# A change to a kernel

A Trainium2 kernel in raw Bass. Each change is traced through the code before it is run; then its result is given, and at the end why.

## The inputs

From the reference program:

~~~python
kernel_name = 'mk_seq_postln_d4_jaxref_r8_7db9e2'
~~~

The reference program's inputs, by name, type and shape:

~~~text
L0_attn_x: float32 [16, 256, 128]
L0_attn_wq_w: float32 [128, 128]
L0_attn_wq_b: float32 [128]
L0_attn_wk_w: float32 [128, 128]
L0_attn_wk_b: float32 [128]
L0_attn_wv_w: float32 [128, 128]
L0_attn_wv_b: float32 [128]
L0_attn_wo_w: float32 [128, 128]
L0_attn_wo_b: float32 [128]
L0_ffn_gate_w: float32 [128, 8]
L0_ffn_gate_b: float32 [8]
L0_ffn_w1: float32 [8, 128, 512]
L0_ffn_b1: float32 [8, 512]
L0_ffn_w2: float32 [8, 512, 128]
L0_ffn_b2: float32 [8, 128]
L1_attn_W_q: float32 [128, 128]
L1_attn_W_dkv: float32 [128, 32]
L1_attn_W_uk: float32 [32, 128]
L1_attn_W_uv: float32 [32, 128]
L1_attn_W_o: float32 [128, 128]
L1_attn_ln_gamma: float32 [32]
L1_attn_ln_beta: float32 [32]
L1_ffn_W_r: float32 [128, 128]
L1_ffn_W_k: float32 [128, 128]
L1_ffn_W_v: float32 [128, 128]
L1_ffn_mu_r: float32 [128]
L1_ffn_mu_k: float32 [128]
L2_attn_bv_q: float32 [16, 8]
L2_attn_bv_k: float32 [16, 8]
L2_attn_bv_v: float32 [16, 8]
L2_ffn_Wg: float32 [128, 8]
L2_ffn_W1: float32 [8, 128, 256]
L2_ffn_b1: float32 [8, 256]
L2_ffn_W2: float32 [8, 256, 128]
L2_ffn_b2: float32 [8, 128]
L3_attn_w_qkv: float32 [384, 128]
L3_attn_b_qkv: float32 [384]
L3_attn_w_o: float32 [128, 128]
L3_attn_b_o: float32 [128]
L3_ffn_W1: float32 [128, 512]
L3_ffn_b1: float32 [512]
L3_ffn_W2: float32 [512, 128]
L3_ffn_b2: float32 [128]
~~~

## The kernel

This version passes the check below. Parts that the changes do not touch are left out, as marked.

~~~python
from contextlib import ExitStack
import numpy as np
import concourse.bass as bass
from concourse import mybir
F32 = mybir.dt.float32
F32R = mybir.dt.float32r
BF16 = mybir.dt.bfloat16
ALU = mybir.AluOpType
ACT = mybir.ActivationFunctionType
AX = mybir.AxisListType
P = 128
B = 16
T = 2
# ... lines 14 to 25 left out
EARLY = 14
# ... lines 27 to 65 left out
        self.S = ctx.enter_context(nc.psum_tensor("S", [P, 2, 2, 512], F32))
# ... lines 67 to 347 left out
        def out_transposes(s, has_front, last=False):
# ... lines 349 to 366 left out
        def output(s, par, last=False):
# ... lines 368 to 736 left out
                    dve.wait_ge(e["add"].sem, e["add"].at(s - 1))
# ... lines 738 to 757 left out
                   .then_inc(e["add"].sem, 1)
                dve.wait_ge(e["add"].sem, e["add"].at(s))
# ... lines 760 to 833 left out
class SoftAttention:
    def __init__(self, c, name, kind, layer, w, select):
# ... lines 836 to 843 left out
        self.experts_after = self.experts_first = None
# ... lines 845 to 847 left out
        self.first, self.last = -3, B
# ... lines 849 to 852 left out
    def pool(self, pool):
# ... lines 854 to 859 left out
            pool.tensor_tensor(c.xres[:], c.X[:, s], w["bo2"][:].unsqueeze(1).broadcast_to((P, T, P)), ALU.add)\
                .then_inc(e["xres"].sem, 1)
        def causal(s, n):
            pool.wait_ge(e["probs"].sem, e["probs"].at(s, n + 1))
            if n % 3 < 2:
                block = c.probs[:, n].rearrange("p b (g t) q -> p (b g) t q", t=T)[:, :, 0, :]
                heads = G
            else:
                block, heads = c.probs[:, n].rearrange("p b g q -> p (b g) q"), 2 * G
            pool.affine_select(block, block, [[0, heads], [1, P]], ALU.is_ge, 0.0, base=0, channel_multiplier=-1)\
                .then_inc(e["sel"].sem, 1)
        def latent_rows(s):
            pool.wait_ge(e["lmv"].sem, e["lmv"].at(s))
            pool.tensor_tensor(w["lve"][:], w["lmv"][:, :, 1], c.eps[:], ALU.add).then_inc(e["lve"].sem, 1)
            pool.wait_ge(e["lve"].sem, e["lve"].at(s))
            pool.tensor_tensor(w["lrstd"][:], w["lve"][:], c.minus_half[:], ALU.pow).then_inc(e["lrstd"].sem, 1)
            pool.wait_ge(e["lrstd"].sem, e["lrstd"].at(s))
            if s > 0:
                pool.wait_ge(e["latt_ps"].sem, e["latt_ps"].at(s - 1))
            for t in range(T):
                pool.tensor_scalar(w["z"][:, t, 0:LAT], w["lat"][:, t, :], w["lmv"][:, t, 0:1], w["lrstd"][:, t:t + 1],
                                   ALU.subtract, ALU.mult).then_inc(e["z"].sem, 1)
        def norm(s):
            norm_rstd(c, e, pool, s)
            pool.wait_ge(e["rstd"].sem, e["rstd"].at(s))
            for t in range(T):
                pool.tensor_scalar(c.X[:, s, t, :], c.res[:, t, :], c.mv[:, t, 0:1], c.rstd[:, t:t + 1],
                                   ALU.subtract, ALU.mult).then_inc(e["x"].sem, 1)
        for k in range(self.first, self.last + 1):
            for j in range(6):
                if self.select and self.live(k):
                    causal(k, j)
                if j == 0 and self.experts_first and k < 0:
                    self.experts_first.pool_gathers(pool, k + 3)
                if j == 0 and self.live(k - 1):
                    residual_rows(k - 1)
# ... lines 896 to 903 stand in the diff
    def pe(self, pe):
        c, e, w, latent = self.c, self.e, self.w, self.kind == "latent"
        def fold():
            if latent:
                for n, weight in enumerate((w["uk"][:, 0, :], w["uk"][:, 1, :], w["uv"][:])):
                    mm = pe.matmul(c.O[:, 1, n:n + 1], weight, w["betac"][:], start=True, stop=True)
                mm.then_inc(self.fold_ps, 1)
                pe.wait_ge(self.fold, 5)
            else:
                pe.wait_ge(self.fold, 1)
            pe.matmul(c.O[:, 1, P:2 * P], w["column"][:], w["wo"][:], start=True, stop=True).then_inc(self.fold_ps, 1)
            pe.wait_ge(self.fold, self.folds)
        def x_transposes(s):
            if s == 2 and self.rest:
                pe.wait_ge(self.rest[0], self.rest[1])
            if latent:
                bank = c.O[:, 1]
                first = self.experts_first.e["x"]
                pe.wait_ge(first.sem, first.at(s))
                if s > 0:
                    pe.wait_ge(e["v"].sem, e["v"].at(s - 1))
            else:
                bank = c.A[:, 0]
                if s > 0:
                    pe.wait_ge(e["ks"].sem, e["ks"].at(s - 1))
            for t in range(T):
                mm = pe.transpose(bank[:, t * P:(t + 1) * P], c.X[:, s, t, :], c.ident[:])
            mm.then_inc(e["xt_ps"].sem, 1)
        def latent_rows(s):
            pe.wait_ge(e["xt"].sem, e["xt"].at(s))
            for t in range(T):
                mm = pe.matmul(c.O[:, 1, t * LAT:(t + 1) * LAT], c.xT[:, t * P:(t + 1) * P], w["dkv"][:], start=True, stop=True)
            mm.then_inc(e["lat_ps"].sem, 1)
        def latent_transposes(s):
            pe.wait_ge(e["z"].sem, e["z"].at(s))
            if s > 0:
# ... lines 940 to 1083 left out
            mm.then_inc(e["out_ps"].sem, 1)
        fold()
        for k in range(self.first, self.last + 1):
            for j in range(6):
                s, n = self.pass1_of(k, j)
                if self.live(s):
                    pass1(s, n)
                if self.live(k):
                    pass2(k, j)
                if j == 0:
                    if self.live(k + 2):
                        values(k + 2)
                    if self.live(k - 1):
                        weighted(k - 1, 1)
                elif j == 1:
                    if self.live(k - 1):
                        out_transposes(k - 1)
                    if latent and self.live(k + 3):
                        x_transposes(k + 3)
                        latent_rows(k + 3)
                elif j == 2:
                    if self.live(k - 1):
                        ctx_transposes(k - 1)
                    if self.live(k + 2):
                        stack(k + 2, 0)
                elif j == 3:
                    if self.live(k - 1):
                        output(k - 1)
                    if self.live(k + 2):
                        stack(k + 2, 1)
                elif j == 4:
                    if self.live(k):
                        weighted(k, 0)
                    if self.live(k + 3):
                        (latent_transposes if latent else x_transposes)(k + 3)
                else:
                    if self.live(k + 3):
# ... lines 1121 to 1128 stand in the diff
            act.wait_ge(e["xt_ps"].sem, e["xt_ps"].at(s))
            if s > 0:
                act.wait_ge(e["proj_ps"].sem, e["proj_ps"].at(s - 1))
                if not latent:
                    act.wait_ge(e["v_ps"].sem, e["v_ps"].at(s - 1))
            act.copy(c.xT[:], c.O[:, 1, 0:L] if latent else c.A[:, 0, 0:L]).then_inc(e["xt"].sem, 1)
        def latent_copy(s):
            act.wait_ge(e["lat_ps"].sem, e["lat_ps"].at(s))
            if s > 0:
                act.wait_ge(e["z"].sem, e["z"].at(s - 1))
            act.copy(w["lat"][:].rearrange("p t i -> p (t i)"), c.O[:, 1, 0:T * LAT]).then_inc(e["latc"].sem, 1)
        def latent_T_copy(s):
            act.wait_ge(e["latt_ps"].sem, e["latt_ps"].at(s))
            if s > 0:
                act.wait_ge(e["proj_ps"].sem, e["proj_ps"].at(s - 1))
                act.wait_ge(e["v_ps"].sem, e["v_ps"].at(s - 1))
            act.copy(w["latT"][:], c.A[:, 0, 0:L]).then_inc(e["latt"].sem, 1)
        def v_copy(s):
            act.wait_ge(e["v_ps"].sem, e["v_ps"].at(s))
            if s >= 3:
                act.wait_ge(e["pv"].sem, e["pv"].at(s - 3))
            act.copy(c.V[:, s % 3, :, :, 0:HD], c.O[:, 1, 0:L].rearrange("p (t h d) -> p t h d", t=T, d=HD))\
                .then_inc(e["v"].sem, 1)
        def round_hi(s):
            act.wait_ge(e["rot"].sem, e["rot"].at(s))
            if s > 0:
                act.wait_ge(e["kst_ps"].sem, e["kst_ps"].at(s - 1))
                act.wait_ge(e["lo"].sem, e["lo"].at(s - 1))
            act.copy(c.hi[:], c.rot[:]).then_inc(e["hi"].sem, 1)
        def q_copy(s):
            act.wait_ge(e["qst_ps"].sem, e["qst_ps"].at(s))
            if s >= 2:
                act.wait_ge(e["qm"].sem, e["qm"].at(s - 2))
            act.copy(c.QS[:, s % 2].rearrange("p g l -> p (g l)"), c.A[:].rearrange("p b n -> p (b n)")).then_inc(e["qs"].sem, 1)
        def k_copy(s):
            act.wait_ge(e["kst_ps"].sem, e["kst_ps"].at(s))
# ... lines 1165 to 1173 left out
                .then_inc(e["probs"].sem, 1)
        def o_copy(s, pr):
            act.wait_ge(e["pv"].sem, e["pv"].at(s, pr + 1))
            if s > 0:
                act.wait_ge(e["ctx_ps"].sem, e["ctx_ps"].at(s - 1))
            act.copy(c.OT[:, 2 * pr:2 * pr + 2].rearrange("p r l -> p (r l)"), c.O[:, 0]).then_inc(e["ot"].sem, 1)
        def ctx_copy(s):
            act.wait_ge(e["ctxt_ps"].sem, e["ctxt_ps"].at(s))
            if s > 0:
                act.wait_ge(e["out_ps"].sem, e["out_ps"].at(s - 1))
            act.copy(c.ctxT[:], c.O[:, 1, 0:L]).then_inc(e["ctxt"].sem, 1)
        for k in range(self.first, self.last + 1):
            for j in range(6):
                if j == 1 and self.live(k - 1):
                    o_copy(k - 1, 1)
                if self.live(k):
                    weights(k, j)
                if j == 0:
                    if self.live(k + 2):
                        v_copy(k + 2)
                elif j == 1:
                    if self.live(k + 2):
                        round_hi(k + 2)
                    if latent and self.live(k + 3):
                        x_copy(k + 3)
                        latent_copy(k + 3)
                elif j == 2:
                    if self.live(k - 1):
                        ctx_copy(k - 1)
                    if self.live(k + 2):
                        q_copy(k + 2)
                elif j == 3:
                    if self.live(k + 2):
                        k_copy(k + 2)
                elif j == 4:
                    if self.live(k):
# ... lines 1210 to 1221 stand in the diff
            if latent:
                dve.memset(w["z"][:], 0.0).then_inc(self.fold, 1)
                dve.tensor_scalar(w["ukf"][0:LAT].rearrange("p s d -> p (s d)"), w["uk"][:].rearrange("p s d -> p (s d)"),
                                  w["gammac"][:], None, ALU.mult).then_inc(self.fold, 1)
                dve.tensor_scalar(w["uvf"][0:LAT], w["uv"][:], w["gammac"][:], None, ALU.mult).then_inc(self.fold, 1)
                dve.wait_ge(self.fold_ps, 1)
                dve.tensor_copy(w["bqk"][:, :, 1], c.O[:, 1, 0:2]).then_inc(self.fold, 1)
                dve.tensor_scalar(w["column"][:], c.ones[:], c.O[:, 1, 2:3], None, ALU.mult).then_inc(self.fold, 1)
                dve.wait_ge(self.fold_ps, 2)
                dve.tensor_copy(w["bo2"][:], c.O[:, 1, P:2 * P]).then_inc(self.fold, 1)
            else:
                dve.tensor_scalar(w["column"][:], c.ones[:], w["bvc"][:], None, ALU.mult).then_inc(self.fold, 1)
                dve.wait_ge(self.fold_ps, 1)
                dve.tensor_tensor(w["bo2"][:], c.O[:, 1, P:2 * P], w["bo"][:], ALU.add).then_inc(self.fold, 1)
            dve.wait_ge(self.fold, self.folds)
        def latent_stats(s):
            dve.wait_ge(e["latc"].sem, e["latc"].at(s))
            for t in range(T):
                dve.bn_stats(w["lstats"][:, t, :], w["lat"][:, t, :]).then_inc(e["lbn"].sem, 1)
            if s > 0:
                dve.wait_ge(e["z"].sem, e["z"].at(s - 1))
            for t in range(T):
                dve.wait_ge(e["lbn"].sem, e["lbn"].at(s, t + 1))
                dve.bn_aggr(w["lmv"][:, t, :], w["lstats"][:, t, :]).then_inc(e["lmv"].sem, 1)
        def products(s, sw):
            if sw == 0 and s > 0:
                dve.wait_ge(e["rot"].sem, e["rot"].at(s - 1))
            dve.wait_ge(e["proj_ps"].sem, e["proj_ps"].at(s, sw + 1))
            for j in range(2):
                dve.scalar_tensor_tensor(c.t12[:, sw, j, :], c.A[:, sw, j * L:(j + 1) * L], w["bqk"][:, sw, j:j + 1],
                                         c.trig[:, self.layer, sw, :], ALU.add, ALU.mult).then_inc(e["t12"].sem, 1)
        def rotate(s):
            dve.wait_ge(e["t12"].sem, e["t12"].at(s))
            if s > 0:
                dve.wait_ge(e["lo"].sem, e["lo"].at(s - 1))
                dve.wait_ge(e["hi"].sem, e["hi"].at(s - 1))
# ... lines 1258 to 1301 left out
                out = c.ctx_sb[:, t, :].rearrange("p (g r d) -> p r g d", g=G, r=G)
                dve.tensor_tensor(out, sums, c.rinv[:, t].unsqueeze(3).broadcast_to((P, G, G, HD)), ALU.mult)\
                    .then_inc(e["ctx"].sem, 1)
        def residual(s):
            dve.wait_ge(e["out_ps"].sem, e["out_ps"].at(s))
            dve.wait_ge(e["xres"].sem, e["xres"].at(s))
            if s > 0:
                dve.wait_ge(e["x"].sem, e["x"].at(s - 1))
            dve.tensor_tensor(c.res[:], c.O[:, 1, 0:L].rearrange("p (t d) -> p t d", t=T), c.xres[:], ALU.add)\
                .then_inc(e["res"].sem, 1)
            norm_stats(c, e, dve, s)
        fold()
        for k in range(self.first, self.last + 1):
            for j in range(6):
                s, n = self.pass1_of(k, j)
                if self.live(s):
                    row_max(s, n)
                if j == 0:
                    if self.live(k + 2):
                        products(k + 2, 1)
                        rotate(k + 2)
                elif j == 1:
                    if self.live(k + 2):
                        round_lo(k + 2)
                    if self.live(k - 1):
                        context(k - 1)
                elif j == 2:
                    if latent and self.live(k + 3):
                        latent_stats(k + 3)
                elif j == 3:
                    if self.live(k - 1):
                        residual(k - 1)
                elif j == 4:
                    if self.live(k + 1):
                        max_columns(k + 1)
                else:
                    if self.live(k + 1):
# ... lines 1339 to 1346 stand in the diff
                    self.experts_first.dve_feed(dve, k + 4)
class ChannelMix:
    def __init__(self, c, name, w):
        self.c, self.w = c, w
        self.e = c.events(zero=1, xin=1, xt_ps=1, xt=1, mixed=2, xk=1, xr=1, k_ps=1, relu=1, act=1,
                          r_ps=1, v_ps=1, gate=1, gated=1, xres=1, **LN_EVENTS)
    def banks(self, par):
        c = self.c
        return [c.S[:, 0, 0], c.S[:, 0, 1], c.S[:, 1, 0], c.S[:, 1, 1]] if par else \
               [c.A[:, 0], c.A[:, 1], c.O[:, 0], c.O[:, 1]]
    def pool(self, pool):
        c, e = self.c, self.e
        def tail(s, par):
            if begun(s - 1):
                count = held(pool, e["res"].at(s - 1))
                pool.wait_ge(c.made, 1)
                pool.wait_ge(e["res"].sem, count)
            pool.tensor_copy(c.xres[:], c.X[:, s]).then_inc(e["xres"].sem, 1)
            norm_rstd(c, e, pool, s)
        def step(k, par, has_tail, has_front):
            if has_tail:
                tail(k - 1, 1 - par)
        pipeline(pool, lambda s, par: None, step, tail)
    def pe(self, pe):
        c, e, w = self.c, self.e, self.w
        def front(s, par):
            pe.wait_ge(e["xin"].sem, e["xin"].at(s))
            if begun(s - 2):
                pe.wait_ge(e["xt"].sem, e["xt"].at(s - 2))
            for t in range(T):
                mm = pe.transpose(self.banks(par)[0][:, t * P:(t + 1) * P], c.xin[:, par, t, :], c.ident[:])
            mm.then_inc(e["xt_ps"].sem, 1)
        def middle(s, par):
            xT, k, r, v = self.banks(par)
            pe.wait_ge(e["xk"].sem, e["xk"].at(s))
            if begun(s - 2):
                pe.wait_ge(e["relu"].sem, e["relu"].at(s - 2))
            pe.matmul(k[:, 0:L], w["wk"][:], w["xk"][:, par], start=True, stop=True).then_inc(e["k_ps"].sem, 1)
            pe.wait_ge(e["xr"].sem, e["xr"].at(s))
            if begun(s - 2):
                pe.wait_ge(e["gate"].sem, e["gate"].at(s - 2))
# ... lines 1388 to 1405 left out
    def act(self, act):
# ... lines 1407 to 1418 left out
        def middle(s, par):
# ... lines 1420 to 1430 left out
            act.activation(w["tanh"][:, par], self.banks(par)[2][:, 0:L], ACT.Tanh, scale=0.5).then_inc(e["gate"].sem, 1)
# ... lines 1432 to 1436 left out
    def dve(self, dve):
# ... lines 1438 to 1458 left out
        def tail(s, par):
            dve.wait_ge(e["v_ps"].sem, e["v_ps"].at(s))
            dve.wait_ge(e["gate"].sem, e["gate"].at(s))
# ... lines 1462 to 1740 left out
class Experts:
    def __init__(self, c, name, layer, w):
# ... lines 1743 to 1747 left out
        self.e = c.events(xin=1, xt_ps=1, xt=1, lg_ps=1, d=1, ex=1, gate=self.NG, sc=1, z=T, z_ps=1, zT=1,
# ... lines 1749 to 1798 left out
    def pe(self, pe):
        c, e, w, NJ = self.c, self.e, self.w, self.NJ
        def front(s, par, n):
# ... lines 1802 to 1809 left out
            elif n == 1:
# ... lines 1811 to 1814 left out
                for t in range(T):
                    mm = pe.matmul(c.A[:, 1, t * NE:(t + 1) * NE], xT[:, t * P:(t + 1) * P], w["gate"][:],
# ... lines 1817 to 1937 left out
    def dve(self, dve):
# ... lines 1939 to 1941 left out
        def gate(s, par, part):
            n = (0, 2, 5, 9, 13, 17)[part]
            def link(ins):
                nonlocal n
                n += 1
                ins.then_inc(e["gate"].sem, 1)
                count = held(dve, e["gate"].at(s, n))
                dve.wait_ge(c.made, 1)
                dve.wait_ge(e["gate"].sem, count)
# ... lines 1951 to 2055 left out
        def front(s, par):
            for part in range(6):
                gate(s, par, part)
            low(s, par)
            start_sum(s)
        def step(k, par, has_tail, has_front):
            for x in range(NE):
                if self.ND:
                    relu(k, x)
                if has_front and 2 <= x <= 6:
                    gate(k + 1, 1 - par, x - 2)
                if x > 0:
                    add(k, par, x - 1)
                if has_front and x == 6:
                    gate(k + 1, 1 - par, 5)
# ... lines 2071 to 2079 left out
class Routed:
# ... lines 2081 to 2083 left out
    def __init__(self, c, name, layer, w):
# ... lines 2085 to 2088 left out
        self.NT = (B * L + NE * (self.SLOTS - 1)) // self.SLOTS
        self.e = c.events(**{"res": 1, "bn": 2, "mv": 2, "ve": 2, "rstd": 1, "nmr": 1, "x": 2})
        names = ("xt_ps", "xt", "lg", "gate", "ex", "rank_ps", "za", "scat", "tx_ps", "hi", "lo", "whi", "wlo",
                 "w2c", "h_ps", "ha", "hd", "y_ps", "yg", "out0", "out1", "got0", "got1", "got2", "got3")
        self.s = {n: c.sem(f"{name}_{n}") for n in names + tuple(f"in{k}" for k in range(self.ROWS_AHEAD))}
        nc = c.nc
        self.rows = nc.dram_tensor(f"{name}_rows", [self.NT * self.SLOTS, P], F32, kind="Internal").ap()
        self.made = nc.dram_tensor(f"{name}_made", [self.NT * self.SLOTS, P], F32, kind="Internal").ap()
        self.LOGITS, self.CHOSEN, self.WEIGHT, self.SLOT = (3, 44), (24, 65), (26, 67), (41, 91)
        self.TILES = 98
        self.xT = [c.rot[:].rearrange("p j l -> p (j l)"), c.xin[:].rearrange("p a t d -> p (a t d)")]
        self.before = self.ready = self.cleared = None
    def columns(self, part):
        return (0, EARLY * T) if part == 0 else (EARLY * T, B * T)
    def z(self, n):
        return self.w["z"][n // (T * B // 2)][:, n // T % (B // 2), n % T, :]
    def scatter(self, pool, first, last):
        s, w = self.s, self.w
        for n in range(first, last):
            pool.wait_ge(s["za"], n + 1)
            pool.indirect_dma_start(self.rows, bass.IndirectOffsetOnAxis(w["sli"][:, n:n + 1], 0), self.z(n), None)\
                .then_inc(s["scat"], 16)
    def pool_early(self, pool, first, last):
        pool.wait_ge(self.cleared, 16)
        pool.wait_ge(self.s["gate"], self.SLOT[0])
        self.scatter(pool, first, last)
    def pool(self, pool):
        c, s, w, e = self.c, self.s, self.w, self.e
        n2 = self.NJ * P
        def fetch(j):
            par = j % 2
            x = pool.value_load(w["te"][0:1, j:j + 1], min_val=0, max_val=NE - 1)
            if j >= 2:
                pool.wait_ge(s["y_ps"], j - 1)
                pool.wait_ge(s["ha"], (j - 1) * self.NA)
                pool.wait_ge(s["hd"], (j - 1) * self.NA)
                pool.wait_ge(s["yg"], j - 1)
# ... lines 2126 to 2131 stand in the diff
        pool.wait_ge(s["gate"], self.TILES)
        for j in range(self.NT):
            fetch(j)
        pool.wait_ge(s["out0"], 16 * ((self.NT + 1) // 2))
        pool.wait_ge(s["out1"], 16 * (self.NT // 2))
        for q in range(4):
            self.gather(pool, q)
        self.scales(pool, 0)
        self.scales(pool, 1)
    def gather(self, pool, q):
        s, w, e = self.s, self.w, self.e
        if q >= 4:
            pool.wait_ge(e["res"].sem, e["res"].at(q - 4))
        for t in range(T):
            pool.indirect_dma_start(w["yt"][:, q % 4, t, :], None, self.made,
                                    bass.IndirectOffsetOnAxis(w["sli"][:, 2 * q + t:2 * q + t + 1], 0))\
                .then_inc(s[f"got{q % 4}"], 16)
    def scales(self, pool, g):
        w, e = self.w, self.e
        first, last = self.FED[g]
        at, count = slice(T * first, T * last), last - first
        n = T * count
        pool.wait_ge(e["mv"].sem, e["mv"].at(last - 1))
        pool.tensor_tensor(w["ves"][:, at], w["mvs"][:, at, 1], w["epss"][:, 0:n], ALU.add).then_inc(e["ve"].sem, count)
        pool.tensor_tensor(w["minus"][:, at], w["zeros"][:, 0:n], w["mvs"][:, at, 0], ALU.subtract).then_inc(e["ve"].sem, count)
        pool.wait_ge(e["ve"].sem, e["ve"].at(last - 1))
        pool.tensor_tensor(w["rstds"][:, at], w["ves"][:, at], w["halves"][:, 0:n], ALU.pow).then_inc(e["rstd"].sem, count)
        pool.wait_ge(e["rstd"].sem, e["rstd"].at(last - 1))
        pool.tensor_tensor(w["nmr"][:, at], w["minus"][:, at], w["rstds"][:, at], ALU.mult).then_inc(e["nmr"].sem, count)
    def pool_gathers(self, pool, step):
        for q in range(4 * step + 4, 4 * step + 8):
            self.gather(pool, q)
        self.scales(pool, step + 2)
    def pool_feed(self, pool, step):
        if step == 2:
            self.scales(pool, 5)
    def sync(self, sp):
        s, w = self.s, self.w
        def load(j):
            if j >= self.ROWS_AHEAD:
                sp.wait_ge(s["tx_ps"], j - self.ROWS_AHEAD + 1)
            sp.dma_start(w["rows"][:, j % self.ROWS_AHEAD].rearrange("p (t d) -> p t d", t=T),
                         self.rows[j * self.SLOTS:(j + 1) * self.SLOTS].rearrange("(t p) d -> p t d", t=T))\
              .then_inc(s[f"in{j % self.ROWS_AHEAD}"], 16)
        def store(j):
            sp.wait_ge(s["yg"], j + 1)
            sp.dma_start(self.made[j * self.SLOTS:(j + 1) * self.SLOTS].rearrange("(t p) d -> p t d", t=T), w["yg"][j % 2])\
              .then_inc(s[f"out{j % 2}"], 16)
        sp.wait_ge(s["scat"], 16 * B * T)
        for j in range(self.ROWS_AHEAD):
            load(j)
        for j in range(self.NT):
            store(j)
            if j + self.ROWS_AHEAD < self.NT:
                load(j + self.ROWS_AHEAD)
    def pair_transposes(self, pe, p):
        c, s = self.c, self.s
        if p < EARLY // 2:
            x, rmax = self.before.e["x"], self.before.e["rmax"]
            pe.wait_ge(x.sem, x.at(2 * p + 1))
            pe.wait_ge(rmax.sem, rmax.at(B - 1))
            bank = c.S[:, 0, 0]
            if p > 0:
                pe.wait_ge(s["xt"], p)
        else:
            bank = c.S[:, 1, 0]
        for n in range(2 * T):
            mm = pe.transpose(bank[:, n * P:(n + 1) * P], c.X[:, 2 * p + n // T, n % T, :], c.ident[:])
        mm.then_inc(s["xt_ps"], 1)
# ... lines 2201 to 2206 stand in the diff
                           start=True, stop=True)
        mm.then_inc(s["lg"], 1)
    def ranks(self, pe, part):
        c, s, w = self.c, self.s, self.w
        first, last = self.columns(part)
        bank, chosen = c.S[:, part, part], w["ohb"][:, first * NE:last * NE]
        width = (last - first) * NE
        pe.wait_ge(s["gate"], self.CHOSEN[part])
        pe.matmul(bank[:, 0:width], w["earlier"][:], chosen, start=True, stop=True)
        pe.matmul(bank[:, L:L + width], w["ones_b"][:], chosen, start=True, stop=True).then_inc(s["rank_ps"], 1)
    def pe_early(self, pe, j):
        if j == 0:
            pe.wait_ge(self.ready[0], self.ready[1])
        first, last = ((0, 1), (1, 3), (3, 5), (5, 7))[j] if j < 4 else (0, 0)
        for p in range(first, last):
            self.pair_transposes(pe, p)
            if p > 0:
                self.pair_logits(pe, p - 1)
        if j == 4:
            self.pair_logits(pe, EARLY // 2 - 1)
        if j == 7:
# ... lines 2228 to 2235 stand in the diff
            if j >= 2:
                pe.wait_ge(s["hi"], j - 1)
                pe.wait_ge(s["lo"], j - 1)
            for t in range(T):
                mm = pe.transpose(c.A[:, j % 2, t * P:(t + 1) * P], w["rows"][:, j % self.ROWS_AHEAD, t * P:(t + 1) * P],
                                  c.ident[:])
            mm.then_inc(s["tx_ps"], 1)
        def hidden(j):
            par = j % 2
            pe.wait_ge(s["lo"], j + 1)
            pe.wait_ge(s["wlo"], j + 1)
            if j >= 2:
                pe.wait_ge(s["ha"], (j - 1) * NA)
                pe.wait_ge(s["hd"], (j - 1) * NA)
            for n in range(NJ):
                half, col = n // NA, (n % NA) * L
                out, chunk = c.S[:, par, half, col:col + L], slice(n * P, (n + 1) * P)
                pe.matmul(out, w["whi"][par][:, chunk], c.hi[:, par], start=True, stop=False)
                pe.matmul(out, w["whi"][par][:, chunk], c.lo[:, par], start=False, stop=False)
                mm = pe.matmul(out, w["wlo"][par][:, chunk], c.hi[:, par], start=False, stop=True)
                if n % NA == NA - 1:
                    mm.then_inc(s["h_ps"], 1)
        def output(j):
            par = j % 2
            pe.wait_ge(s["ha"], (j + 1) * NA)
            pe.wait_ge(s["hd"], (j + 1) * NA)
            pe.wait_ge(s["w2c"], 3 * j + 3)
            if j >= 2:
                pe.wait_ge(s["yg"], j - 1)
            for t in range(T):
                for n in range(NJ):
                    mm = pe.matmul(c.O[:, par, t * P:(t + 1) * P], w["h"][:, par, n, t * P:(t + 1) * P],
                                   w["w2c"][:, par, n * P:(n + 1) * P], start=n == 0, stop=n == NJ - 1)
            mm.then_inc(s["y_ps"], 1)
        tile_transposes(0)
        for j in range(self.NT):
            hidden(j)
            if j + 1 < self.NT:
                tile_transposes(j + 1)
            if j > 0:
                output(j - 1)
        output(self.NT - 1)
    def act_exponentials(self, act, part):
        first, last = self.columns(part)
        act.wait_ge(self.s["gate"], self.LOGITS[part])
        act.activation(self.w["EX"][:, first:last], self.w["LG"][:, first:last], ACT.Exp).then_inc(self.s["ex"], 1)
    def weighted_rows(self, act, first, last):
        c, s, w = self.c, self.s, self.w
        for n in range(first, last):
            act.activation(self.z(n), c.X[:, n // T, n % T, :], ACT.Copy, scale=w["wt"][:, n:n + 1]).then_inc(s["za"], 1)
    def act_early(self, act, j):
        if j == 1:
            act.wait_ge(self.s["gate"], self.WEIGHT[0])
            self.weighted_rows(act, 0, 12)
        elif j == 5:
# ... lines 2291 to 2296 stand in the diff
        def weights_hi(j):
            x = act.value_load(w["te"][0:1, j:j + 1], min_val=0, max_val=NE - 1)
            if j >= 2:
                act.wait_ge(s["h_ps"], 2 * (j - 1))
                act.wait_ge(s["wlo"], j - 1)
            act.copy(w["whi"][j % 2], w["w1"][:, x, :]).then_inc(s["whi"], 1)
        def rows_hi(j):
            act.wait_ge(s["tx_ps"], j + 1)
            if j >= 2:
                act.wait_ge(s["h_ps"], 2 * (j - 1))
                act.wait_ge(s["lo"], j - 1)
            act.copy(c.hi[:, j % 2], c.A[:, j % 2, 0:L]).then_inc(s["hi"], 1)
        def relu(j):
            par = j % 2
            act.wait_ge(s["h_ps"], 2 * j + 1)
            act.wait_ge(s["w2c"], 3 * j + 1)
            if j >= 2:
                act.wait_ge(s["y_ps"], j - 1)
            for n in range(NA):
                act.activation(w["h"][:, par, n], c.S[:, par, 0, n * L:(n + 1) * L], ACT.Relu, bias=w["b1c"][:, par, n:n + 1])\
                   .then_inc(s["ha"], 1)
        act.wait_ge(s["gate"], self.TILES)
        weights_hi(0)
        rows_hi(0)
        for j in range(self.NT):
            if j + 1 < self.NT:
                weights_hi(j + 1)
                rows_hi(j + 1)
            relu(j)
        self.rows_write(act, 0)
        self.rows_write(act, 1)
    def rows_write(self, act, q):
        c, w, e = self.c, self.w, self.e
        act.wait_ge(e["nmr"].sem, e["nmr"].at(q))
        for t in range(T):
            n = 2 * q + t
# ... lines 2333 to 2335 left out
        first, last = self.FED[step + 1]
        for q in range(first, last):
            self.rows_write(act, q)
    def link(self, dve, ins):
        self.linked += 1
        ins.then_inc(self.s["gate"], 1)
        dve.wait_ge(self.s["gate"], self.linked)
    def pair_copy(self, dve, p):
# ... lines 2344 to 2347 left out
        dve.tensor_copy(self.xT[p % 2], c.S[:, 0, 0] if p < EARLY // 2 else c.S[:, 1, 0]).then_inc(s["xt"], 1)
    def choose(self, dve, part):
        c, s, w = self.c, self.s, self.w
        first, last = self.columns(part)
        N = last - first
        def link(ins):
            self.link(dve, ins)
        def by_token(col):
            return col.unsqueeze(2).broadcast_to((P, N, NE))
        def by_expert(r):
            return r.unsqueeze(1).broadcast_to((P, N, NE))
        LG, EX, PR, T1, OH1, OH2, C = (w[k][:, first:last, :] for k in ("LG", "EX", "PR", "T1", "OH1", "OH2", "C"))
        mx, total, inv, v1, m1, v2, m2, top = (w["tok"][:, k, first:last] for k in range(8))
        dve.wait_ge(s["lg"], last // (2 * T))
        link(dve.tensor_tensor(LG, c.S[:, 0, 1, first * NE:last * NE].rearrange("p (j x) -> p j x", x=NE),
                               by_expert(w["bg"][:]), ALU.add))
        link(dve.tensor_reduce(mx, LG, AX.X, ALU.max, negate=True))
        link(dve.tensor_tensor(LG, LG, by_token(mx), ALU.add))
        assert self.linked == self.LOGITS[part]
        dve.wait_ge(s["ex"], part + 1)
        link(dve.tensor_reduce(total, EX, AX.X, ALU.add))
        link(dve.reciprocal(inv, total))
        link(dve.tensor_tensor(PR, EX, by_token(inv), ALU.mult))
        link(dve.tensor_reduce(v1, PR, AX.X, ALU.max))
        link(dve.tensor_tensor(T1, PR, by_token(v1), ALU.is_equal))
        link(dve.tensor_tensor(T1, T1, by_expert(w["down"][:]), ALU.mult))
        link(dve.tensor_reduce(m1, T1, AX.X, ALU.max))
        link(dve.tensor_tensor(OH1, by_expert(w["down"][:]), by_token(m1), ALU.is_equal))
        link(dve.scalar_tensor_tensor(C, OH1, -2.0, PR, ALU.mult, ALU.add))
        link(dve.tensor_reduce(v2, C, AX.X, ALU.max))
        link(dve.tensor_tensor(T1, C, by_token(v2), ALU.is_equal))
        link(dve.tensor_tensor(T1, T1, by_expert(w["down"][:]), ALU.mult))
        link(dve.tensor_reduce(m2, T1, AX.X, ALU.max))
        link(dve.tensor_tensor(OH2, by_expert(w["down"][:]), by_token(m2), ALU.is_equal))
        link(dve.tensor_tensor(T1, OH1, OH2, ALU.add))
        link(dve.tensor_tensor(C, T1, PR, ALU.mult))
        link(dve.scalar_tensor_tensor(T1, C, 0.0, by_expert(w["up"][:]), ALU.is_gt, ALU.mult))
        link(dve.tensor_reduce(top, T1, AX.X, ALU.max))
        link(dve.tensor_tensor(OH1, by_expert(w["up"][:]), by_token(top), ALU.is_equal))
        link(dve.tensor_tensor(T1, C, OH1, ALU.mult))
        link(dve.tensor_copy(w["ohb"][:, first * NE:last * NE].rearrange("p (j x) -> p j x", x=NE), OH1))
        assert self.linked == self.CHOSEN[part]
        link(dve.tensor_reduce(w["wt"][:, first:last], T1, AX.X, ALU.add))
        link(dve.memset(mx, 0.0))
        assert self.linked == self.WEIGHT[part]
    def slots(self, dve, part):
        c, s, w = self.c, self.s, self.w
        first, last = self.columns(part)
# ... lines 2396 to 2408 left out
        bank, width = c.S[:, part, part], N * NE
# ... lines 2410 to 2437 left out
            link(dve.tensor_tensor(upto, upto, totals, ALU.subtract))
            link(dve.scalar_tensor_tensor(shift, starts, float(self.SLOTS), shift, ALU.mult, ALU.add))
            link(dve.tensor_tensor(upto_x, upto_x, shift.unsqueeze(2).broadcast_to((P, NE, N)), ALU.add))
            link(dve.tensor_tensor(T1, bank[:, 0:width].rearrange("p (j x) -> p j x", x=NE),
                                   upto.rearrange("p (x j) -> p j x", x=NE), ALU.add))
            link(dve.tensor_scalar(cap, ends, float(self.SLOTS), None, ALU.mult))
            link(dve.tensor_tensor(OH2, T1, by_expert(cap), ALU.is_ge))
            link(dve.scalar_tensor_tensor(C, OH2, float(self.SLOTS), by_expert(jump), ALU.mult, ALU.mult))
            link(dve.tensor_tensor(T1, T1, C, ALU.add))
        link(dve.tensor_tensor(T1, T1, OH1, ALU.mult))
        link(dve.tensor_reduce(mx, T1, AX.X, ALU.add))
        link(dve.tensor_copy(w["sli"][:, first:last], mx))
        assert self.linked == self.SLOT[part]
    def tile_experts(self, dve):
        w, NT = self.w, self.NT
        ends, ends2 = w["per"][:, 2], w["per"][:, 7]
        tiles = w["tiles"][:, 0:NT].unsqueeze(2).broadcast_to((P, NT, NE))
        past, tef, tef2 = w["past"][:, 0:NT], w["tef"][:, 0:NT], w["tef2"][:, 0:NT]
        self.link(dve, dve.tensor_tensor(past, tiles, ends.unsqueeze(1).broadcast_to((P, NT, NE)), ALU.is_ge))
        self.link(dve, dve.tensor_reduce(tef, past, AX.X, ALU.add))
        self.link(dve, dve.scalar_tensor_tensor(tef, past[:, :, NE - 1], -float(NE), tef, ALU.mult, ALU.add))
        self.link(dve, dve.tensor_tensor(past, tiles, ends2.unsqueeze(1).broadcast_to((P, NT, NE)), ALU.is_ge))
        self.link(dve, dve.tensor_reduce(tef2, past, AX.X, ALU.add))
        self.link(dve, dve.tensor_tensor(tef, tef, tef2, ALU.add))
        self.link(dve, dve.tensor_scalar(w["te"][:, 0:NT], tef, float(NE - 1), None, ALU.min))
        assert self.linked == self.TILES
    def dve_early(self, dve, j):
        if j == 0:
            dve.wait_ge(self.ready[0], self.ready[1])
            self.linked = 0
        first, last = ((0, 1), (1, 3), (3, 5), (5, 7))[j] if j < 4 else (0, 0)
        for p in range(first, last):
            self.pair_copy(dve, p)
        if j == 4:
            self.choose(dve, 0)
        if j == 6:
# ... lines 2474 to 2480 stand in the diff
        def weights_lo(j):
            x = dve.value_load(w["te"][0:1, j:j + 1], min_val=0, max_val=NE - 1)
            dve.wait_ge(s["whi"], j + 1)
            if j >= 2:
                dve.wait_ge(s["h_ps"], 2 * (j - 1))
            dve.tensor_tensor(w["wlo"][j % 2], w["w1"][:, x, :], w["whi"][j % 2].bitcast(F32), ALU.subtract).then_inc(s["wlo"], 1)
        def rows_lo(j):
            dve.wait_ge(s["hi"], j + 1)
            if j >= 2:
                dve.wait_ge(s["h_ps"], 2 * (j - 1))
            dve.tensor_tensor(c.lo[:, j % 2], c.A[:, j % 2, 0:L], c.hi[:, j % 2].bitcast(F32), ALU.subtract).then_inc(s["lo"], 1)
        def relu(j):
            par = j % 2
            dve.wait_ge(s["h_ps"], 2 * j + 2)
            dve.wait_ge(s["w2c"], 3 * j + 1)
            if j >= 2:
                dve.wait_ge(s["y_ps"], j - 1)
            for k in range(NA):
                dve.tensor_scalar(w["h"][:, par, NA + k], c.S[:, par, 1, k * L:(k + 1) * L], w["b1c"][:, par, NA + k:NA + k + 1],
                                  0.0, ALU.add, ALU.max).then_inc(s["hd"], 1)
        def finish(j):
            dve.wait_ge(s["y_ps"], j + 1)
            dve.wait_ge(s["w2c"], 3 * j + 3)
            if j >= 2:
                dve.wait_ge(s[f"out{j % 2}"], 16 * (j // 2))
            dve.tensor_tensor(w["yg"][j % 2], c.O[:, j % 2, 0:L].rearrange("p (t d) -> p t d", t=T),
                              w["b2c"][:, j % 2].unsqueeze(1).broadcast_to((P, T, P)), ALU.add).then_inc(s["yg"], 1)
        weights_lo(0)
        rows_lo(0)
        for j in range(self.NT):
            if j + 1 < self.NT:
                weights_lo(j + 1)
                rows_lo(j + 1)
            relu(j)
            if j > 0:
                finish(j - 1)
# ... lines 2517 to 2532 left out
def build(nc, x, out, d):
    with ExitStack() as ctx:
# ... lines 2535 to 2590 left out
        for layer, hidden in ((0, d["w1_0"].shape[2]), (2, d["w1_2"].shape[2])):
            nj = hidden // P
            moe[layer] = m = dict(
                hidden=hidden, w1=sb(f"ew1_{layer}", [P, NE, hidden]), w2=sb(f"ew2_{layer}", [P, NE * nj, P]),
                b1=sb(f"eb1_{layer}", [P, NE * nj]), b2=sb(f"eb2_{layer}", [NE, P]), gate=sb(f"eg_{layer}", [P, NE]),
# ... lines 2596 to 2600 left out
            load(f"moe{layer}", m["gate"][:], d[f"gate_{layer}"])
# ... lines 2602 to 2617 left out
        routed = dict(
            hidden=m0["hidden"], w1=m0["w1"], gate=m0["gate"], bg=m0["bg"],
# ... lines 2620 to 2659 left out
        phases[0][1].experts_after = phases[2][1].experts_first = phases[1][1]
# ... lines 2661 to 2731 left out
            dve.tensor_scalar(routed["earlier"][:], c.mask_f[:, 0], 0.0, None, ALU.is_lt).then_inc(made, 1)
# ... lines 2733 to 2753 left out
def shape_constants():
# ... lines 2755 to 2758 left out
    slots = {0: (0, 1), 1: (2,), 2: (0, 2), 3: (1,)}
    spread = np.zeros((P, 4, G, P), f)
    for kind, ss in slots.items():
# ... lines 2762 to 2781 left out
def layout(inputs):
# ... lines 2783 to 2800 left out
    for layer, pre, names in ((0, "L0_ffn_", ("gate_w", "w1", "b1", "w2", "b2")), (2, "L2_ffn_", ("Wg", "W1", "b1", "W2", "b2"))):
        gate, w1, b1, w2, b2 = (a[pre + n] for n in names)
        out[f"gate_{layer}"], out[f"b2_{layer}"] = gate, b2
# ... lines 2804 to 2827 left out
~~~

## The check

Each version is built for the chip and then run in the instruction-level simulator with its race detector on. The run must end, and the outputs must be finite and agree with the reference within bounds. A version can fail by a data race, a semaphore race, a deadlock, NaN or inf, wrong values, a read of memory that it has not written, or a refusal by the build. The simulator fills memory that was never written with NaN and refuses most reads of bytes that still belong to an earlier tile.

## Change 1, to the kernel above

~~~diff
--- before.py
+++ after.py
@@ -896,8 +896,6 @@
                 if j == 3 and self.kind == "latent" and self.live(k + 3):
                     latent_rows(k + 3)
                 if j == 4 and self.live(k - 1):
-                    if self.experts_after and k == self.last:
-                        self.experts_after.pool_early(pool, 0, 6)
                     norm(k - 1)
             if self.experts_first and k < 0:
                 self.experts_first.pool_feed(pool, k + 3)
@@ -1121,8 +1119,6 @@
                         projections(k + 3)
                     if self.live(k + 1):
                         maxima(k + 1)
-                if self.experts_after and k >= B - 1:
-                    self.experts_after.pe_early(pe, j if k == B - 1 else 6 + j)
     def act(self, act):
         c, e, w, latent = self.c, self.e, self.w, self.kind == "latent"
         def x_copy(s):
@@ -1210,12 +1206,8 @@
                         o_copy(k, 0)
                     if self.live(k + 3):
                         (latent_T_copy if latent else x_copy)(k + 3)
-                if self.experts_after and (k, j) == (B - 1, 5):
-                    self.experts_after.act_exponentials(act, 0)
                 if self.experts_first and j == 5 and -3 <= k <= 0:
                     self.experts_first.act_feed(act, k + 4)
-                if self.experts_after and k == B:
-                    self.experts_after.act_early(act, j)
     def dve(self, dve):
         c, e, w, latent = self.c, self.e, self.w, self.kind == "latent"
         def fold():
@@ -1339,8 +1331,6 @@
                         add_max(k + 1)
                     if self.live(k + 3):
                         products(k + 3, 0)
-                if self.experts_after and k >= B - 1:
-                    self.experts_after.dve_early(dve, j if k == B - 1 else 6 + j)
                 if self.experts_first and (k, j) == (self.first, 0):
                     self.experts_first.dve_feed(dve, 0)
                 if self.experts_first and j == 3 and k < 0:
@@ -2126,6 +2116,7 @@
             pool.tensor_copy(w["b1c"][:, par, 0:self.NJ], w["b1x"][:, x, :]).then_inc(s["w2c"], 1)
             pool.tensor_copy(w["w2c"][:, par, 0:n2], w["w2x"][:, x, :]).then_inc(s["w2c"], 1)
             pool.tensor_copy(w["b2c"][:, par], w["b2x"][:, x, :]).then_inc(s["w2c"], 1)
+        self.pool_early(pool, 0, 6)
         self.scatter(pool, 6, EARLY * T)
         pool.wait_ge(s["gate"], self.SLOT[1])
         self.scatter(pool, EARLY * T, B * T)
@@ -2201,6 +2192,8 @@
     def pair_logits(self, pe, p):
         c, s, w = self.c, self.s, self.w
         pe.wait_ge(s["xt"], p + 1)
+        if p == EARLY // 2:
+            pe.wait_ge(s["gate"], 1)
         for i in range(2 * T):
             n = 2 * T * p + i
             mm = pe.matmul(c.S[:, 0, 1, n * NE:(n + 1) * NE], self.xT[p % 2][:, i * P:(i + 1) * P], w["gate"][:],
@@ -2228,8 +2221,11 @@
             self.ranks(pe, 0)
     def pe(self, pe):
         c, s, w, NJ, NA = self.c, self.s, self.w, self.NJ, self.NA
+        for j in range(5):
+            self.pe_early(pe, j)
         self.pair_transposes(pe, EARLY // 2)
         self.pair_logits(pe, EARLY // 2)
+        self.ranks(pe, 0)
         self.ranks(pe, 1)
         def tile_transposes(j):
             pe.wait_ge(s[f"in{j % self.ROWS_AHEAD}"], 16 * (j // self.ROWS_AHEAD + 1))
@@ -2291,6 +2287,9 @@
             self.weighted_rows(act, 12, EARLY * T)
     def act(self, act):
         c, s, w, e, NJ, NA = self.c, self.s, self.w, self.e, self.NJ, self.NA
+        self.act_exponentials(act, 0)
+        act.wait_ge(s["gate"], self.WEIGHT[0])
+        self.weighted_rows(act, 0, EARLY * T)
         self.act_exponentials(act, 1)
         act.wait_ge(s["gate"], self.WEIGHT[1])
         self.weighted_rows(act, EARLY * T, B * T)
@@ -2474,7 +2473,11 @@
             self.slots(dve, 0)
     def dve(self, dve):
         c, s, w, e, NJ, NA = self.c, self.s, self.w, self.e, self.NJ, self.NA
+        for j in range(4):
+            self.dve_early(dve, j)
         self.pair_copy(dve, EARLY // 2)
+        self.choose(dve, 0)
+        self.slots(dve, 0)
         self.choose(dve, 1)
         self.slots(dve, 1)
         self.tile_experts(dve)
~~~

### Trace

Step 1. Hunks in order.
- SoftAttention.pool: `pool_early(pool, 0, 6)` removed from k == last, j == 4.
- SoftAttention.pe: the `pe_early` calls at k = 15 and 16 removed.
- SoftAttention.act: `act_exponentials(act, 0)` and `act_early` removed.
- SoftAttention.dve: `dve_early` removed.
- Routed.pool: `pool_early(pool, 0, 6)` added before `scatter(pool, 6, 28)`. Touches `cleared`, `gate`, `za`, `scat`, `sli`, z.
- pair_logits: for p == 7, a new wait gate >= 1 ahead of the writes to S[:,0,1].
- Routed.pe: `pe_early` 0..4 first, then pair 7, then `ranks(0)`, `ranks(1)`. Banks S00, S01, S10, S11.
- Routed.act: exponentials 0, wait gate 26, weighted rows 0..27, then the old part 1.
- Routed.dve: `dve_early` 0..3, pair_copy(7), choose(0), slots(0), then the old part 1.

Step 2. Is every early piece still issued exactly once? PE: j=0 gives transposes 0; j=1 gives 1, 2 and logits 0, 1; j=2 gives 3, 4 and logits 2, 3; j=3 gives 5, 6 and logits 4, 5; j=4 gives `pair_logits(pe, EARLY // 2 - 1)` = logits 6. The j == 7 item, `self.ranks(pe, 0)`, is now explicit. DVE: copies 0 | 1, 2 | 3, 4 | 5, 6, and the j == 4 and j == 6 items are explicit. ACT rows 0..11 and 12..27 become 0..27. Pool scatters 0..5, then 6..27, then 28..31, which totals 32 = B*T, matching `sp.wait_ge(s["scat"], 16 * B * T)`. Nothing is lost or doubled.

Step 3. Do the gate counts keep their constants? `self.linked = 0` still runs, in `dve_early(0)`. choose(0) ends at 3, 24 and 26; slots(0) at 41; choose(1) at 44, 65, 67; slots(1) at 91; tile_experts adds 7 for 98. pair_copy increments only `xt`, so placing copy 7 ahead of choose(0) shifts no count. The asserts hold.

Step 4. PE and DVE by hand over the pairs.
- p=0: PE waits `ready`, x.at(1), rmax.at(15), writes S00, xt_ps = 1. DVE copies, xt = 1.
- p=1: `pe.wait_ge(s["xt"], p)` needs xt 1, so S00 is not overwritten while being read. Logits 0 waits xt 1.
- p=2: transposes wait xt 2; DVE copy 2 reuses xT[0], which logits 0 read. The guard of that copy is in the left-out lines 2344 to 2347. Pairs 0 to 6 have the order that they had before. Logits p-2 is always issued on PE before transposes p, and matmuls complete in program order per the Trainium skill's TensorE page, so xt_ps = p+1 already implies that logits p-2 finished.
- p=6: transposes wait xt 6, then logits 5 waits xt 6; next logits 6 waits xt 7.
- p=7: transposes go to S10 after logits 6; copy 7 then writes xT[1], last read by logits 5, already complete by the same argument.

Step 5. Can the new wait gate >= 1 form a cycle? PE sits in logits 7 after transposes 7 have been issued, so xt_ps = 8 arrives without gate. DVE finishes copy 7 (xt = 8), enters choose(0), and waits `lg` >= 28//4 = 7; logits 6 is ahead of the blocked logits 7, so lg = 7 is reached. The first link raises gate to 1 and PE goes on. DVE links to 3, then waits ex >= 1; ACT waits gate 3 and supplies it. DVE reaches 24; PE's `ranks(0)` waits 24 and raises rank_ps to 1, which slots(0) needs before reading the ranks. ACT passes gate 26. DVE reaches 41, then choose(1) with lg 8 = 32//4, and gate 44 releases the second exponentials. PE `ranks(1)` waits 65. No circle closes. Had `ranks(0)` stood before logits 6 the chain would have stalled, but it does not.

Step 6. PSUM bank by bank.
- S01: in choose(0), DVE reads it only in the first link, columns 0 to 28*NE. Logits 7 writes the same bank. The increment sits on that reading instruction, and `if p == EARLY // 2: pe.wait_ge(s["gate"], 1)` holds PE back until it has completed. The bank collision that the Trainium skill's PSUM page warns of, with disjoint columns included, is excluded here. choose(1) reads after lg 8.
- S00: `ranks(0)` writes it after gate 24; its last reader, copy 6, finished before logits 6.
- S10: written by transposes 7 and read by copy 7, ordered by xt_ps.
- S11: written by `ranks(1)` after gate 65, when slots(0) on S00 is long over.
All groups are start=True, stop=True, so cleared written-bits hurt no open accumulation.

Step 7. Does transposes 7 read X[:,14:16] before it is written? The else branch has no wait on x, and it had none before. The phase switch lies in left-out lines of `build`. The old `ranks(0)` wait on gate 24 said nothing about x.at(15), because Pool's `norm(15)` came after its own wait on gate 41. So the removed waits never supplied this order, and moving `ranks(0)` behind transposes 7 takes away no order with x. The same goes for S10's earlier readers: gate 24 followed DVE instructions from k = 15. Whatever orders the phases is not printed.

Step 8. Are the attention semaphores still usable in the later phase? x.at(1) .. x.at(13) and rmax.at(15) are absolute counts. No clear is printed, and the phase-2 attention likewise waits on another phase's `x`. A value already passed makes the wait immediate.

Step 9. SBUF. Weighted rows 0..27 write z after gate 26 and read X and wt[:, 0:28]. choose(1) writes wt[:, 28:32] and its own column slices, so ACT reading and DVE writing touch different bytes. Logits 7 may be reading xT[1] (xin) at that moment. Whether z shares bytes with xin is not printed, but previously copy 7 wrote xin after the early z rows had been written and while scatters 6..27 were outstanding, so sharing would have destroyed z. EX columns 0:28 and 28:32 are disjoint. `sli` columns used by the scatters of 0..27 were completed by gate 41; slots(1) writes 28:32. `rows_write` into X comes at the end of the same ACT queue, behind NT tiles that depend on every scatter.

Step 10. Pool. `pool_early` waits `cleared` 16 and gate 41, then za n+1; ACT supplies za from gate 26 on without Pool. In the printed lines, DVE's chain to 41 waits for nothing that Pool issues in or behind `pool_early`. `scat` increments by 16 each and is waited on only at the total 512. The scatters still follow the clearing of rows, through the same Pool queue wait.

Step 11. Do the removals starve anything in attention? No printed attention wait names `xt`, `lg`, `gate`, `za` or `scat`. Pool's norm(15) now merely starts earlier.

Step 12. Weighing. The riskiest new access is logits 7 into S01 beside choose(0)'s read of that bank; the gate >= 1 wait closes it, and its release does not depend on logits 7. The remaining doubt is the unseen phase switch and the unseen waits in pair_copy and slots. No fault was found; the forecast is a pass, with the early work merely serialized after attention.

Verdict before the run: it passes the check (chance of passing: 92 in 100).

### Result

The version passed the check. It also gave the right result on a Trainium2 chip.

## Why change 1 passed

A near version failed with a data race:

~~~text
PsumBankConflict: PSUM bank conflict (core 0): PE WRITE(S) and the earlier DVE READ(S) both use PSUM bank 3, partitions 0-31, and nothing orders them: the earlier instruction is DVE instruction #424 and engine PE is only synchronized with DVE instructions through #423.
Prior Instruction I-19720 : DVE TensorTensor wait:S[moe0_lg]>=7 out=[dt.float32@t12_set:[[1024, 128], [1, 224]]] in=[dt.float32@S_set+512:[[2048, 128], [1, 224]], dt.float32@ebg_0_set:[[8, 128], [0, 28], [1, 8]]] op=AluOpType.add  update:S[moe0_gate]++1
[cut]
~~~

From that version to this one:

~~~diff
--- before.py
+++ after.py
@@ -2193,4 +2193,6 @@
         c, s, w = self.c, self.s, self.w
         pe.wait_ge(s["xt"], p + 1)
+        if p == EARLY // 2:
+            pe.wait_ge(s["gate"], 1)
         for i in range(2 * T):
             n = 2 * T * p + i
~~~

The change could most easily have broken at bank `S[:, 0, 1]`. DVE's first instruction in `choose(0)` reads columns 0 to 223 there, and `pair_logits(7)` writes that bank in columns 224 to 255. The columns are disjoint, but the bank is the same. The rule comes from the message and the Trainium skill's PSUM page: PE and DVE may not use one bank and quadrant unordered.

In the kernel before the change `ranks(0)` ran at `j == 7` of `pe_early`, and its wait on gate 24 stood on PE before logits 7. Now `ranks(0)` follows logits 7, so that cover is gone. The added `if p == EARLY // 2: pe.wait_ge(s["gate"], 1)` replaces it. The reading `tensor_tensor` itself makes the first increment of gate.

The near version lacks only those two lines. Its message names that read: `S[moe0_lg]>=7`, input `S_set+512` with 224 columns, `moe0_gate` incremented by 1, and PE synchronized with DVE only through #423, one short of #424. The PE write carries no id; it is likely the first matmul of `pair_logits(7)`.

The wait cannot stall: `choose(0)` needs lg 7, which logits 6 supplies ahead of it, and copy 7 precedes `choose(0)` on DVE.

The trace in hindsight. The forecast was right, and step 6 decided it, with step 5 showing that the wait is released. Step 11 is false as worded: "No printed attention wait names `xt`". Attention's PE code waits on `e["xt"].sem`, its own event and not `s["xt"]`, so the conclusion stands. Step 9's claim that "sharing would have destroyed z" is a guess; no printed line shows where z lies in SBUF. Step 7's "The same goes for S10's earlier readers" does not follow from its own reason: those readers are ACT's, and the old gate 24 came after `ex` 1, whose exponentials stood on ACT behind its reads of S10 at k = 15, so it did order transposes 7 behind them. In the new order logits 6, which waits on xt 7 from DVE's copy 6, stands before transposes 7. Step 4's guard of copies, step 5's rank_ps wait in `slots(0)` and step 7's phase switch rest on left-out lines. The simulator pass settles these doubts for the checker; on the chip only a right result is reported.

To carry over. When a PE block holding a semaphore wait is moved behind another PE write, check whether that wait also ordered the write against a DVE read of the same PSUM bank, even at disjoint columns.
